# A change to a kernel

A Trainium2 kernel in Tile for eight cores. Each change is traced through the code before it is run; then its result is given, and at the end why.

## The inputs

From the reference program:

~~~python
kernel_name = 'mk_cond_seq_d2_seqx_r4_63f1ce'
~~~

The reference program's inputs, by name, type and shape, before any split over the cores:

~~~text
x: bfloat16 [64, 64, 256]
cond_256: bfloat16 [64, 64]
L0_cond_attn_gamma_w: bfloat16 [256, 64]
L0_cond_attn_beta_w: bfloat16 [256, 64]
L0_cond_W_q: bfloat16 [256, 256]
L0_cond_W_k: bfloat16 [256, 256]
L0_cond_W_v: bfloat16 [256, 256]
L0_cond_W_o: bfloat16 [256, 256]
L0_cond_attn_alpha_w: bfloat16 [256, 64]
L0_cond_ffn_gamma_w: bfloat16 [256, 64]
L0_cond_ffn_beta_w: bfloat16 [256, 64]
L0_cond_gate_w: bfloat16 [1024, 256]
L0_cond_hidden_w: bfloat16 [1024, 256]
L0_cond_out_w: bfloat16 [256, 1024]
L0_cond_out_b: bfloat16 [256]
L0_cond_ffn_alpha_w: bfloat16 [256, 64]
L1_cond_weight: bfloat16 [256]
L1_cond_bias: bfloat16 [256]
L1_cond_lin_w: bfloat16 [256, 64]
L1_cond_lin_b: bfloat16 [256]
~~~

## The kernel

This version passes the check below.

~~~python
import numpy as np
import ml_dtypes
import concourse.bass as bass
from concourse import mybir
BF = mybir.dt.bfloat16
F32 = mybir.dt.float32
ALU = mybir.AluOpType
ACTF = mybir.ActivationFunctionType
AX = mybir.AxisListType
ALL = ("core_a", "core_b", "hbm")
def input_shard_spec():
    return {"x": (ALL, None, None), "cond_256": (ALL, None)}
def kernel(tc, ins, outs):
    nc = tc.nc
    out = outs[0]
    pe, dve, act, pool, sp = nc.tensor, nc.vector, nc.scalar, nc.gpsimd, nc.sync
    tab = np.zeros((128, 160), np.float32)
    tab[:, :128] = np.eye(128)
    for p in range(128):
        tab[p, 128 + (p // 64) * 16:128 + (p // 64) * 16 + 16] = 1.0
    tab_d = nc.inline_tensor(tab.astype(ml_dtypes.bfloat16), name="ctab")
    e8 = np.zeros((8, 512), np.float32)
    for b in range(8):
        e8[b, b * 64:(b + 1) * 64] = 1.0
    e8_d = nc.inline_tensor(e8.astype(ml_dtypes.bfloat16), name="ce8")
    msk = np.zeros((128, 2), np.float32)
    for p in range(128):
        msk[p, (p // 16) % 2] = 1.0
    msk_d = nc.inline_tensor(msk, name="cmsk")
    def bc(ap, shape):
        return ap.to_broadcast(shape)
    with (
        tc.sbuf_pool(name="w", bufs=1) as W,
        tc.sbuf_pool(name="act", bufs=1) as A,
        tc.sbuf_pool(name="tmp", bufs=2) as T,
        tc.psum_pool(name="ps", bufs=4) as PM,
        tc.psum_pool(name="pss", bufs=4) as PSS,
    ):
        x_sb = A.tile([128, 4, 256], BF, name="x_sb")
        sp.dma_start(out=x_sb[:], in_=ins["x"][:, :, :].rearrange("b l d -> (b l) d").rearrange("(t p) d -> p t d", p=128))
        cst = W.tile([128, 160], BF, name="cst")
        act.dma_start(out=cst[:], in_=tab_d[:, :])
        ident = cst[:, 0:128]
        onesbd = cst[:, 128:160]
        E8 = W.tile([8, 512], BF, name="E8")
        act.dma_start(out=E8[:], in_=e8_d[:, :])
        mk = W.tile([128, 2], F32, name="mk")
        act.dma_start(out=mk[:], in_=msk_d[:, :])
        cond = W.tile([8, 64], BF, name="cond")
        act.dma_start(out=cond[:], in_=ins["cond_256"][:, :])
        wc = W.tile([128, 2, 8, 64], BF, name="wc")
        names = ["L0_cond_attn_gamma_w", "L0_cond_attn_alpha_w", "L0_cond_ffn_gamma_w", "L0_cond_ffn_alpha_w",
                 "L0_cond_attn_beta_w", "L0_cond_ffn_beta_w", "L1_cond_lin_w"]
        for i, n in enumerate(names):
            (sp if i % 2 else act).dma_start(out=wc[:, :, i, :], in_=ins[n][:, :].rearrange("(c p) t -> p c t", p=128))
        wnat = {}
        for n in ["L0_cond_W_q", "L0_cond_W_k", "L0_cond_W_v", "L0_cond_W_o"]:
            wnat[n] = W.tile([128, 2, 256], BF, name=n)
            sp.dma_start(out=wnat[n][:], in_=ins[n][:, :].rearrange("(c p) d -> p c d", p=128))
        gate_n = W.tile([128, 8, 256], BF, name="gate_n")
        sp.dma_start(out=gate_n[:], in_=ins["L0_cond_gate_w"][:, :].rearrange("(c p) d -> p c d", p=128))
        hid_n = W.tile([128, 8, 256], BF, name="hid_n")
        act.dma_start(out=hid_n[:], in_=ins["L0_cond_hidden_w"][:, :].rearrange("(c p) d -> p c d", p=128))
        ow_n = W.tile([128, 2, 1024], BF, name="ow_n")
        sp.dma_start(out=ow_n[:], in_=ins["L0_cond_out_w"][:, :].rearrange("(c p) d -> p c d", p=128))
        rows = W.tile([1, 2, 256], BF, name="rows")
        act.dma_start(out=rows[:, 0, :], in_=ins["L0_cond_out_b"][None, :])
        act.dma_start(out=rows[:, 1, :], in_=ins["L1_cond_lin_b"][None, :])
        wb = W.tile([128, 2, 256], BF, name="wb")
        pool.dma_start(out=wb[:, 0, :], in_=ins["L1_cond_weight"][:].partition_broadcast(128))
        pool.dma_start(out=wb[:, 1, :], in_=ins["L1_cond_bias"][:].partition_broadcast(128))
        one1 = W.tile([1, 128], BF, name="one1")
        pool.memset(one1[:], 1.0)
        nhalf = W.tile([128, 4], F32, name="nhalf")
        pool.memset(nhalf[:], -0.5)
        vbd = A.tile([128, 8, 8, 2, 16], BF, name="vbd")
        pool.memset(vbd[:], 0.0)
        cp = [0]
        def evac(o, i):
            cp[0] += 1
            if cp[0] % 2:
                dve.tensor_copy(out=o, in_=i)
            else:
                act.copy(out=o, in_=i)
        cond2 = W.tile([8, 2, 64], BF, name="cond2")
        for h in range(2):
            dve.tensor_copy(out=cond2[:, h, :], in_=cond[:])
        p = PM.tile([128, 512], F32, tag="mm", name="p_t")
        pe.matmul(p[:], lhsT=cond2[:].rearrange("p a b -> p (a b)"), rhs=E8[:], start=True, stop=True)
        tT = W.tile([128, 512], BF, name="tT")
        dve.tensor_copy(out=tT[:], in_=p[:])
        p = PM.tile([128, 4, 256], BF, tag="mm", name="p_wc")
        for pr in range(4):
            for c in range(2):
                if pr < 3:
                    pe.transpose(p[:, pr, c * 128:(c + 1) * 128], wc[:, c, 2 * pr:2 * pr + 2, :].rearrange("p a b -> p (a b)"), ident)
                else:
                    pe.transpose(p[0:64, pr, c * 128:(c + 1) * 128], wc[:, c, 6, :], ident)
        wcT = W.tile([128, 4, 256], BF, name="wcT")
        dve.tensor_copy(out=wcT[:, 0:3, :], in_=p[:, 0:3, :])
        dve.tensor_copy(out=wcT[0:64, 3, :], in_=p[0:64, 3, :])
        def cw(i):
            h = i % 2
            return wcT[h * 64:(h + 1) * 64, i // 2, :], tT[h * 64:(h + 1) * 64, :]
        nat = {}
        for key, i in (("g1", 0), ("a1", 1), ("g2", 2), ("a2", 3)):
            w_, t_ = cw(i)
            nat[key] = A.tile([128, 4, 256], BF, name="nat_" + key)
            for h in range(2):
                p = PM.tile([128, 2, 256], F32, tag="mm", name="p_nat")
                for j in range(2):
                    t = 2 * h + j
                    pe.matmul(p[:, j, :], lhsT=t_[:, t * 128:(t + 1) * 128], rhs=w_, start=True, stop=True)
                evac(nat[key][:, 2 * h:2 * h + 2, :], p[:])
        W2 = W.tile([128, 256], BF, name="W2")
        pool.tensor_tensor(out=W2[:], in0=wb[:, 0, :], in1=wb[:, 0, :], op=ALU.mult)
        B2 = A.tile([128, 4, 256], F32, name="B2")
        w_, t_ = cw(6)
        tar = A.tile([128, 4, 256], F32, name="tar")
        for h in range(2):
            p = PM.tile([128, 2, 256], F32, tag="mm", name="p_tar")
            for j in range(2):
                t = 2 * h + j
                pe.matmul(p[:, j, :], lhsT=t_[:, t * 128:(t + 1) * 128], rhs=w_, start=True, stop=False)
                pe.matmul(p[:, j, :], lhsT=one1[:], rhs=rows[:, 1, :], start=False, stop=True)
            act.activation(out=tar[:, 2 * h:2 * h + 2, :], in_=p[:], func=ACTF.Tanh)
        for t in range(4):
            pool.tensor_tensor(out=tar[:, t, :], in0=tar[:, t, :], in1=wb[:, 1, :], op=ALU.add)
            pool.tensor_tensor(out=tar[:, t, :], in0=tar[:, t, :], in1=wb[:, 0, :], op=ALU.mult)
            pool.tensor_tensor(out=B2[:, t, :], in0=tar[:, t, :], in1=wb[:, 1, :], op=ALU.add)
        def transpose_w(dst, src_blocks):
            n = len(src_blocks)
            for s in range(0, n, 8):
                m = min(8, n - s)
                p = PM.tile([128, 1024], BF, tag="mm", name="p_wt")
                for j in range(m):
                    pe.transpose(p[:, j * 128:(j + 1) * 128], src_blocks[s + j], ident)
                evac(dst[:, s * 128:(s + m) * 128], p[:, :m * 128])
        wT = {}
        for n in ["L0_cond_W_q", "L0_cond_W_k", "L0_cond_W_v"]:
            wT[n] = W.tile([128, 2, 256], BF, name=n + "T")
            transpose_w(wT[n][:].rearrange("p a b -> p (a b)"),
                        [wnat[n][:, oc, kc * 128:(kc + 1) * 128] for kc in range(2) for oc in range(2)])
        woT = W.tile([128, 2, 256], BF, name="woT")
        wop = W.tile([128, 2, 2, 4, 2, 16], BF, name="wop")
        for oc in range(2):
            for c in range(2):
                pool.tensor_copy(out=wop[:, oc, :, :, c, :],
                                 in_=wnat["L0_cond_W_o"][:, oc, c * 128:(c + 1) * 128].rearrange("p (r h d) -> p h r d", r=4, h=2, d=16))
        transpose_w(woT[:].rearrange("p a b -> p (a b)"),
                    [wop[:, oc, h2].rearrange("p r c d -> p (r c d)") for h2 in range(2) for oc in range(2)])
        gT = W.tile([128, 2, 1024], BF, name="gT")
        transpose_w(gT[:].rearrange("p a b -> p (a b)"),
                    [gate_n[:, oc, kc * 128:(kc + 1) * 128] for kc in range(2) for oc in range(8)])
        uT = W.tile([128, 2, 1024], BF, name="uT")
        transpose_w(uT[:].rearrange("p a b -> p (a b)"),
                    [hid_n[:, oc, kc * 128:(kc + 1) * 128] for kc in range(2) for oc in range(8)])
        owT = W.tile([128, 8, 256], BF, name="owT")
        transpose_w(owT[:].rearrange("p a b -> p (a b)"),
                    [ow_n[:, oc, kc * 128:(kc + 1) * 128] for kc in range(8) for oc in range(2)])
        def rstd_of(ss, n, inv, eps, key):
            ms = T.tile([128, n], F32, tag="ms" + key, name="ms")
            dve.tensor_scalar(out=ms[:], in0=ss, scalar1=inv, scalar2=eps, op0=ALU.mult, op1=ALU.add)
            r = T.tile([128, n], F32, tag="r" + key, name="r")
            pool.tensor_tensor(out=r[:], in0=ms[:], in1=nhalf[:, :n], op=ALU.pow)
            return r
        def ada_norm(src, tiles, gkey, bi, dst, key):
            n = len(tiles)
            ss = T.tile([128, n], F32, tag="ss" + key, name="ss")
            for j, t in enumerate(tiles):
                sq = T.tile([128, 256], BF, tag="sq" + key, name="sq")
                act.activation(out=sq[:], in_=src(t), func=ACTF.Square, accum_out=ss[:, j:j + 1])
            r = rstd_of(ss[:], n, 1.0 / 256, 1e-6, key)
            hn = T.tile([128, n, 256], BF, tag="hn" + key, name="hn")
            w_, t_ = cw(bi)
            p = PM.tile([128, 2, n * 128], F32, tag="mm", name="p_hT")
            for j, t in enumerate(tiles):
                dve.scalar_tensor_tensor(out=hn[:, j, :], in0=src(t), scalar=r[:, j:j + 1], in1=nat[gkey][:, t, :],
                                         op0=ALU.mult, op1=ALU.mult)
                for c in range(2):
                    o = p[:, c, j * 128:(j + 1) * 128]
                    pe.matmul(o, lhsT=hn[:, j, c * 128:(c + 1) * 128], rhs=ident, start=True, stop=False)
                    pe.matmul(o, lhsT=w_[:, c * 128:(c + 1) * 128], rhs=t_[:, t * 128:(t + 1) * 128], start=False, stop=True)
            evac(dst, p[:])
        h1T = A.tile([128, 2, 512], BF, name="h1T")
        x1 = A.tile([128, 4, 256], F32, name="x1")
        h2T = A.tile([128, 2, 512], BF, name="h2T")
        actT = A.tile([128, 8, 512], BF, name="actT")
        res = A.tile([128, 4, 256], BF, name="res")
        def attention(hf):
            tiles = [2 * hf, 2 * hf + 1]
            tok = slice(hf * 256, hf * 256 + 256)
            ada_norm(lambda t: x_sb[:, t, :], tiles, "g1", 4, h1T[:, :, tok], "a")
            qb = T.tile([128, 2, 4, 2, 64], BF, tag="qb", name="qb")
            kT = T.tile([128, 2, 4, 64], BF, tag="kT", name="kT")
            p = PM.tile([128, 2, 4, 64], F32, tag="mm", name="p_q")
            for c in range(2):
                for kc in range(2):
                    pe.matmul(p[:, c], lhsT=wT["L0_cond_W_q"][:, kc, c * 128:(c + 1) * 128], rhs=h1T[:, kc, tok],
                              start=kc == 0, stop=kc == 1)
            for h2 in range(2):
                if h2 == 0:
                    dve.tensor_scalar(out=qb[:, :, :, h2, :], in0=p[:], scalar1=mk[:, h2:h2 + 1], scalar2=None, op0=ALU.mult)
                else:
                    act.activation(out=qb[:, :, :, h2, :], in_=p[:], func=ACTF.Copy, scale=mk[:, h2:h2 + 1])
            p = PM.tile([128, 2, 4, 64], F32, tag="mm", name="p_k")
            for c in range(2):
                for kc in range(2):
                    pe.matmul(p[:, c], lhsT=wT["L0_cond_W_k"][:, kc, c * 128:(c + 1) * 128], rhs=h1T[:, kc, tok],
                              start=kc == 0, stop=kc == 1)
            evac(kT[:], p[:])
            p = PM.tile([128, 4, 128], F32, tag="mm", name="p_v")
            for j in range(4):
                b = hf * 4 + j
                for kc in range(2):
                    for c in range(2):
                        pe.matmul(p[c * 64:(c + 1) * 64, j, :], lhsT=h1T[:, kc, b * 64:(b + 1) * 64],
                                  rhs=wT["L0_cond_W_v"][:, kc, c * 128:(c + 1) * 128], start=kc == 0, stop=kc == 1,
                                  skip_group_check=True)
            for c in range(2):
                evac(vbd[c * 64:(c + 1) * 64, hf * 4:hf * 4 + 4, :, c, :],
                     p[c * 64:(c + 1) * 64].rearrange("p b (h d) -> p b h d", d=16))
            S = [PSS.tile([128, 4, 2, 64], F32, tag="s", name="S") for r in range(4)]
            for b in range(4):
                for c in range(2):
                    for r in range(4):
                        ps_ = slice(32 * r, 32 * r + 32)
                        pe.matmul(S[r][:, b, c, :], lhsT=qb[ps_, c, b].rearrange("p a b -> p (a b)"), rhs=kT[ps_, c, b, :],
                                  start=(b == 0 and c == 0), stop=False, tile_position=(32 * r, 0), skip_group_check=True)
            negM = T.tile([128, 4, 8], BF, tag="negM", name="negM")
            P = T.tile([128, 4, 4, 128], BF, tag="P", name="P")
            PT = T.tile([128, 4, 4, 128], BF, tag="PT", name="PT")
            for r in range(4):
                dve.tensor_reduce(out=negM[:, r, :], in_=S[r][:].rearrange("p b c k -> p (b c) k"), axis=AX.X, op=ALU.max, negate=True)
                pe.matmul(S[r][:].rearrange("p b c k -> p (b c) k"), lhsT=ident, rhs=negM[:, r, :, None].to_broadcast([128, 8, 64]),
                          start=False, stop=True, skip_group_check=True)
                act.activation(out=P[:, r], in_=S[r][:].rearrange("p b c k -> p b (c k)"), func=ACTF.Exp, scale=0.25)
            for rp in range(2):
                p = PM.tile([128, 2, 4, 128], BF, tag="mm", name="p_pt")
                for j in range(2):
                    for b in range(4):
                        pe.transpose(p[:, j, b, :], P[:, 2 * rp + j, b, :], ident)
                evac(PT[:, 2 * rp:2 * rp + 2], p[:])
            pO = PM.tile([128, 2, 4, 64], F32, tag="mm", name="p_o")
            pL = PM.tile([128, 4, 2, 64], F32, tag="mm", name="p_l")
            for b in range(4):
                for h2 in range(2):
                    for r in range(4):
                        pe.matmul(pO[32 * r:32 * r + 32, h2, b, :],
                                  lhsT=vbd[:, hf * 4 + b, 2 * r + h2].rearrange("p c d -> p (c d)"),
                                  rhs=PT[:, r, b, h2 * 64:(h2 + 1) * 64], start=True, stop=True, skip_group_check=True)
            for r in range(4):
                pe.matmul(pL[32 * r:32 * r + 32].rearrange("p a b c -> p (a b c)"), lhsT=onesbd,
                          rhs=PT[:, r].rearrange("p a b -> p (a b)"), start=True, stop=True, skip_group_check=True)
            R = T.tile([128, 4, 2, 64], F32, tag="R", name="R")
            dve.reciprocal(out=R[:], in_=pL[:])
            OT = T.tile([128, 2, 4, 64], BF, tag="OT", name="OT")
            dve.tensor_tensor(out=OT[:], in0=pO[:], in1=R[:].rearrange("p b h q -> p h b q"), op=ALU.mult)
            p = PM.tile([128, 2, 256], F32, tag="mm", name="p_wo")
            for j in range(2):
                for h2 in range(2):
                    pe.matmul(p[:, j, :], lhsT=OT[:, h2, 2 * j:2 * j + 2, :].rearrange("p a b -> p (a b)"), rhs=woT[:, h2, :],
                              start=h2 == 0, stop=h2 == 1)
            tmp = T.tile([128, 2, 256], F32, tag="t1", name="t1")
            dve.tensor_tensor(out=tmp[:], in0=p[:], in1=nat["a1"][:, tiles[0]:tiles[0] + 2, :], op=ALU.mult)
            pool.tensor_tensor(out=x1[:, tiles[0]:tiles[0] + 2, :], in0=tmp[:], in1=x_sb[:, tiles[0]:tiles[0] + 2, :], op=ALU.add)
        def ffn(hf):
            tiles = [2 * hf, 2 * hf + 1]
            tok = slice(hf * 256, hf * 256 + 256)
            ada_norm(lambda t: x1[:, t, :], tiles, "g2", 5, h2T[:, :, tok], "f")
            for hp in range(4):
                pg = PM.tile([128, 2, 256], F32, tag="mm", name="p_g")
                pu = PM.tile([128, 2, 256], F32, tag="mm", name="p_u")
                for j in range(2):
                    hc = 2 * hp + j
                    for kc in range(2):
                        pe.matmul(pg[:, j, :], lhsT=gT[:, kc, hc * 128:(hc + 1) * 128], rhs=h2T[:, kc, tok], start=kc == 0, stop=kc == 1)
                    for kc in range(2):
                        pe.matmul(pu[:, j, :], lhsT=uT[:, kc, hc * 128:(hc + 1) * 128], rhs=h2T[:, kc, tok], start=kc == 0, stop=kc == 1)
                sg = T.tile([128, 2, 256], BF, tag="sg", name="sg")
                act.activation(out=sg[:], in_=pg[:], func=ACTF.Silu)
                dve.tensor_tensor(out=actT[:, 2 * hp:2 * hp + 2, tok], in0=pu[:], in1=sg[:], op=ALU.mult)
            py = PM.tile([128, 2, 256], F32, tag="mm", name="p_y")
            for j, t in enumerate(tiles):
                for hc in range(8):
                    pe.matmul(py[:, j, :], lhsT=actT[:, hc, t * 128:(t + 1) * 128], rhs=owT[:, hc, :], start=hc == 0, stop=False)
                pe.matmul(py[:, j, :], lhsT=one1[:], rhs=rows[:, 0, :], start=False, stop=True)
            tmp = T.tile([128, 2, 256], F32, tag="t2", name="t2")
            dve.tensor_tensor(out=tmp[:], in0=py[:], in1=nat["a2"][:, tiles[0]:tiles[0] + 2, :], op=ALU.mult)
            y = T.tile([128, 2, 256], F32, tag="y", name="y")
            pool.tensor_tensor(out=y[:], in0=tmp[:], in1=x1[:, tiles[0]:tiles[0] + 2, :], op=ALU.add)
            mv = T.tile([128, 2, 2], F32, tag="mv", name="mv")
            for j in range(2):
                st = T.tile([128, 6], F32, tag="st", name="st")
                dve.bn_stats(out=st[:], in_=y[:, j, :])
                dve.bn_aggr(out=mv[:, j, :], in_=st[:])
            r = rstd_of(mv[:, :, 1], 2, 1.0, 1e-5, "l")
            for j, t in enumerate(tiles):
                n = T.tile([128, 256], F32, tag="n", name="n")
                dve.tensor_scalar(out=n[:], in0=y[:, j, :], scalar1=mv[:, j, 0:1], scalar2=r[:, j:j + 1], op0=ALU.subtract, op1=ALU.mult)
                dve.tensor_tensor(out=n[:], in0=n[:], in1=W2[:], op=ALU.mult)
                dve.tensor_tensor(out=res[:, t, :], in0=n[:], in1=B2[:, t, :], op=ALU.add)
        attention(0)
        attention(1)
        ffn(0)
        ffn(1)
        every = A.tile([128, 8, 1024], BF, name="every")
        with tc.collective(replica_groups=[list(range(8))], shared_outs=[every[:]], sems=1) as cc:
            (recv,) = cc.sems
            inc = cc.remote_dma_broadcast_einops(every[:], res[:].rearrange("p t d -> p (t d)"), remote_sem=recv, repeat="R p f -> S p R f")
            cc.wait_inc(recv, inc, acquire=[every[:]])
        of = out[:, :, :].rearrange("b l d -> (b l) d").rearrange("(r t p) d -> r p t d", r=8, p=128)
        for r in range(8):
            (sp if r % 2 else act).dma_start(out=of[r], in_=every[:, r, :].rearrange("p (t d) -> p t d", t=4))
~~~

## The check

Each version is built for the chip and then run in the instruction-level simulator with its race detector on. The run must end, and the outputs must be finite and agree with the reference within bounds. A version can fail by a data race, a semaphore race, a deadlock, NaN or inf, wrong values, a read of memory that it has not written, or a refusal by the build. The simulator fills memory that was never written with NaN and refuses most reads of bytes that still belong to an earlier tile. Tile gives a tile its slot at its first write; tiles of one tag take their slots in the order in which the code first writes them, while other ready work may be reordered; a deadlock over slots is found when the kernel is built. The race detector takes semaphore waits and drains, with what follows from them, as order. Queue order serves between TensorE's matmuls and transposes, except in the row-tile case below; on another engine it does not order a compute instruction's write after an earlier compute instruction's read, whatever the distance. It also counts as data races, when nothing orders them, two engines on one PSUM bank and 32-partition quadrant, reads included; two matmuls from different row tiles of one tiling mode into one bank and quadrant; and two Pool instructions in which different Q7 cores both read or both write the same 16 partitions, the cores being counted from each operand's start partition. A wait on an engine's compute instruction covers its earlier compute instructions. Most reads of SBUF or PSUM bytes last written under another tensor's name are refused, padding included.

## Change 1, to the kernel above

~~~diff
--- before.py
+++ after.py
@@ -14,166 +14,175 @@
     nc = tc.nc
     out = outs[0]
     pe, dve, act, pool, sp = nc.tensor, nc.vector, nc.scalar, nc.gpsimd, nc.sync
-    tab = np.zeros((128, 160), np.float32)
-    tab[:, :128] = np.eye(128)
-    for p in range(128):
-        tab[p, 128 + (p // 64) * 16:128 + (p // 64) * 16 + 16] = 1.0
-    tab_d = nc.inline_tensor(tab.astype(ml_dtypes.bfloat16), name="ctab")
-    e8 = np.zeros((8, 512), np.float32)
-    for b in range(8):
-        e8[b, b * 64:(b + 1) * 64] = 1.0
-    e8_d = nc.inline_tensor(e8.astype(ml_dtypes.bfloat16), name="ce8")
+    id_d = nc.inline_tensor(np.eye(128, dtype=np.float32).astype(ml_dtypes.bfloat16), name="cident")
     msk = np.zeros((128, 2), np.float32)
     for p in range(128):
         msk[p, (p // 16) % 2] = 1.0
     msk_d = nc.inline_tensor(msk, name="cmsk")
-    def bc(ap, shape):
-        return ap.to_broadcast(shape)
     with (
         tc.sbuf_pool(name="w", bufs=1) as W,
         tc.sbuf_pool(name="act", bufs=1) as A,
         tc.sbuf_pool(name="tmp", bufs=2) as T,
-        tc.psum_pool(name="ps", bufs=4) as PM,
         tc.psum_pool(name="pss", bufs=4) as PSS,
+        tc.psum_pool(name="psm", bufs=2) as PMM,
+        tc.psum_pool(name="psf", bufs=2) as PFL,
     ):
         x_sb = A.tile([128, 4, 256], BF, name="x_sb")
-        sp.dma_start(out=x_sb[:], in_=ins["x"][:, :, :].rearrange("b l d -> (b l) d").rearrange("(t p) d -> p t d", p=128))
-        cst = W.tile([128, 160], BF, name="cst")
-        act.dma_start(out=cst[:], in_=tab_d[:, :])
-        ident = cst[:, 0:128]
-        onesbd = cst[:, 128:160]
-        E8 = W.tile([8, 512], BF, name="E8")
-        act.dma_start(out=E8[:], in_=e8_d[:, :])
+        xv = ins["x"][:, :, :].rearrange("b l d -> (b l) d").rearrange("(t p) d -> p t d", p=128)
+        idt = W.tile([128, 128], BF, name="idt")
+        ident = idt[:, :]
+        cond2 = W.tile([8, 2, 64], BF, name="cond2")
+        wc = W.tile([128, 2, 8, 64], BF, name="wc")
         mk = W.tile([128, 2], F32, name="mk")
+        wnat = {}
+        cnames = ["L0_cond_attn_gamma_w", "L0_cond_attn_beta_w", "L0_cond_attn_alpha_w", "L0_cond_ffn_gamma_w",
+                  "L0_cond_ffn_beta_w", "L0_cond_ffn_alpha_w", "L1_cond_lin_w"]
+        def ld_c(eng, i):
+            eng.dma_start(out=wc[:, :, i, :], in_=ins[cnames[i]][:, :].rearrange("(c p) t -> p c t", p=128))
+        def ld_w(eng, n, rows_, cols):
+            wnat[n] = W.tile([128, rows_ // 128, cols], BF, name=n)
+            eng.dma_start(out=wnat[n][:], in_=ins[n][:, :].rearrange("(c p) d -> p c d", p=128))
+        act.dma_start(out=cond2[:], in_=ins["cond_256"][:, None, :].to_broadcast([8, 2, 64]))
+        sp.dma_start(out=x_sb[:, 0:2, :], in_=xv[:, 0:2, :])
+        act.dma_start(out=idt[:], in_=id_d[:, :])
+        ld_c(sp, 0)
+        ld_c(act, 1)
+        ld_w(sp, "L0_cond_W_q", 256, 256)
         act.dma_start(out=mk[:], in_=msk_d[:, :])
-        cond = W.tile([8, 64], BF, name="cond")
-        act.dma_start(out=cond[:], in_=ins["cond_256"][:, :])
-        wc = W.tile([128, 2, 8, 64], BF, name="wc")
-        names = ["L0_cond_attn_gamma_w", "L0_cond_attn_alpha_w", "L0_cond_ffn_gamma_w", "L0_cond_ffn_alpha_w",
-                 "L0_cond_attn_beta_w", "L0_cond_ffn_beta_w", "L1_cond_lin_w"]
-        for i, n in enumerate(names):
-            (sp if i % 2 else act).dma_start(out=wc[:, :, i, :], in_=ins[n][:, :].rearrange("(c p) t -> p c t", p=128))
-        wnat = {}
-        for n in ["L0_cond_W_q", "L0_cond_W_k", "L0_cond_W_v", "L0_cond_W_o"]:
-            wnat[n] = W.tile([128, 2, 256], BF, name=n)
-            sp.dma_start(out=wnat[n][:], in_=ins[n][:, :].rearrange("(c p) d -> p c d", p=128))
-        gate_n = W.tile([128, 8, 256], BF, name="gate_n")
-        sp.dma_start(out=gate_n[:], in_=ins["L0_cond_gate_w"][:, :].rearrange("(c p) d -> p c d", p=128))
-        hid_n = W.tile([128, 8, 256], BF, name="hid_n")
-        act.dma_start(out=hid_n[:], in_=ins["L0_cond_hidden_w"][:, :].rearrange("(c p) d -> p c d", p=128))
-        ow_n = W.tile([128, 2, 1024], BF, name="ow_n")
-        sp.dma_start(out=ow_n[:], in_=ins["L0_cond_out_w"][:, :].rearrange("(c p) d -> p c d", p=128))
+        ld_w(act, "L0_cond_W_k", 256, 256)
+        ld_w(sp, "L0_cond_W_v", 256, 256)
+        sp.dma_start(out=x_sb[:, 2:4, :], in_=xv[:, 2:4, :])
+        ld_c(act, 2)
+        ld_w(sp, "L0_cond_W_o", 256, 256)
+        ld_c(act, 3)
+        ld_w(sp, "L0_cond_gate_w", 1024, 256)
+        ld_c(act, 4)
+        ld_w(act, "L0_cond_hidden_w", 1024, 256)
+        ld_w(sp, "L0_cond_out_w", 256, 1024)
+        ld_c(act, 5)
+        ld_c(act, 6)
         rows = W.tile([1, 2, 256], BF, name="rows")
-        act.dma_start(out=rows[:, 0, :], in_=ins["L0_cond_out_b"][None, :])
-        act.dma_start(out=rows[:, 1, :], in_=ins["L1_cond_lin_b"][None, :])
         wb = W.tile([128, 2, 256], BF, name="wb")
+        pool.dma_start(out=rows[:, 0, :], in_=ins["L0_cond_out_b"][None, :])
+        pool.dma_start(out=rows[:, 1, :], in_=ins["L1_cond_lin_b"][None, :])
         pool.dma_start(out=wb[:, 0, :], in_=ins["L1_cond_weight"][:].partition_broadcast(128))
         pool.dma_start(out=wb[:, 1, :], in_=ins["L1_cond_bias"][:].partition_broadcast(128))
         one1 = W.tile([1, 128], BF, name="one1")
-        pool.memset(one1[:], 1.0)
         nhalf = W.tile([128, 4], F32, name="nhalf")
         pool.memset(nhalf[:], -0.5)
-        vbd = A.tile([128, 8, 8, 2, 16], BF, name="vbd")
+        pool.memset(one1[:], 1.0)
+        vbd = A.tile([128, 8, 8, 34], BF, name="vbd")
         pool.memset(vbd[:], 0.0)
-        cp = [0]
-        def evac(o, i):
-            cp[0] += 1
-            if cp[0] % 2:
+        pool.memset(vbd[0:64, :, :, 32:33], 1.0)
+        pool.memset(vbd[64:128, :, :, 33:34], 1.0)
+        def evac(o, i, e):
+            if e == "d":
                 dve.tensor_copy(out=o, in_=i)
             else:
                 act.copy(out=o, in_=i)
-        cond2 = W.tile([8, 2, 64], BF, name="cond2")
-        for h in range(2):
-            dve.tensor_copy(out=cond2[:, h, :], in_=cond[:])
-        p = PM.tile([128, 512], F32, tag="mm", name="p_t")
-        pe.matmul(p[:], lhsT=cond2[:].rearrange("p a b -> p (a b)"), rhs=E8[:], start=True, stop=True)
+        p = PFL.tile([128, 8], F32, tag="fl", name="p_t")
+        pe.matmul(p[:], lhsT=cond2[:].rearrange("p a b -> p (a b)"), rhs=idt[0:8, 0:8], start=True, stop=True)
         tT = W.tile([128, 512], BF, name="tT")
-        dve.tensor_copy(out=tT[:], in_=p[:])
-        p = PM.tile([128, 4, 256], BF, tag="mm", name="p_wc")
-        for pr in range(4):
+        dve.tensor_copy(out=tT[:].rearrange("p (b l) -> p b l", b=8), in_=p[:, :, None].to_broadcast([128, 8, 64]))
+        wcT = W.tile([128, 4, 256], BF, name="wcT")
+        def cond_pair(pr, e):
+            p = PFL.tile([128, 256], BF, tag="fl", name="p_wc")
+            k = 128 if pr < 3 else 64
             for c in range(2):
-                if pr < 3:
-                    pe.transpose(p[:, pr, c * 128:(c + 1) * 128], wc[:, c, 2 * pr:2 * pr + 2, :].rearrange("p a b -> p (a b)"), ident)
-                else:
-                    pe.transpose(p[0:64, pr, c * 128:(c + 1) * 128], wc[:, c, 6, :], ident)
-        wcT = W.tile([128, 4, 256], BF, name="wcT")
-        dve.tensor_copy(out=wcT[:, 0:3, :], in_=p[:, 0:3, :])
-        dve.tensor_copy(out=wcT[0:64, 3, :], in_=p[0:64, 3, :])
+                pe.transpose(p[0:k, c * 128:(c + 1) * 128],
+                             wc[:, c, 2 * pr:2 * pr + k // 64, :].rearrange("p a b -> p (a b)"), ident)
+            evac(wcT[0:k, pr, :], p[0:k, :], e)
         def cw(i):
             h = i % 2
             return wcT[h * 64:(h + 1) * 64, i // 2, :], tT[h * 64:(h + 1) * 64, :]
         nat = {}
-        for key, i in (("g1", 0), ("a1", 1), ("g2", 2), ("a2", 3)):
+        def make_nat(key, i, h, e):
             w_, t_ = cw(i)
-            nat[key] = A.tile([128, 4, 256], BF, name="nat_" + key)
+            if h == 0:
+                nat[key] = A.tile([128, 4, 256], BF, name="nat_" + key)
+            p = PFL.tile([128, 2, 256], F32, tag="fl", name="p_nat")
+            for j in range(2):
+                t = 2 * h + j
+                pe.matmul(p[:, j, :], lhsT=t_[:, t * 128:(t + 1) * 128], rhs=w_, start=True, stop=True)
+            evac(nat[key][:, 2 * h:2 * h + 2, :], p[:], e)
+        def transpose_w(dst, src_blocks, engs):
+            n = len(src_blocks)
+            for k, s in enumerate(range(0, n, 8)):
+                m = min(8, n - s)
+                p = PFL.tile([128, 1024], BF, tag="fl", name="p_wt")
+                for j in range(m):
+                    pe.transpose(p[:, j * 128:(j + 1) * 128], src_blocks[s + j], ident)
+                evac(dst[:, s * 128:(s + m) * 128], p[:, :m * 128], engs[k % len(engs)])
+        wT = {}
+        def make_qkv(n, e):
+            wT[n] = W.tile([128, 2, 256], BF, name=n + "T")
+            transpose_w(wT[n][:].rearrange("p a b -> p (a b)"),
+                        [wnat[n][:, oc, kc * 128:(kc + 1) * 128] for kc in range(2) for oc in range(2)], e)
+        cond_pair(0, "d")
+        make_nat("g1", 0, 0, "d")
+        make_qkv("L0_cond_W_q", "a")
+        make_qkv("L0_cond_W_k", "d")
+        make_qkv("L0_cond_W_v", "a")
+        make_nat("g1", 0, 1, "d")
+        woT = W.tile([128, 2, 256], BF, name="woT")
+        gT = W.tile([128, 2, 1024], BF, name="gT")
+        uT = W.tile([128, 2, 1024], BF, name="uT")
+        owT = W.tile([128, 8, 256], BF, name="owT")
+        W2 = W.tile([128, 256], BF, name="W2")
+        Cb = W.tile([128, 256], F32, name="Cb")
+        B2 = A.tile([128, 4, 256], F32, name="B2")
+        tar = A.tile([128, 4, 256], F32, name="tar")
+        def setup_rest():
+            cond_pair(1, "a")
+            make_nat("a1", 2, 0, "a")
+            make_nat("a1", 2, 1, "d")
+            wop = W.tile([128, 2, 2, 4, 2, 16], BF, name="wop")
+            for oc in range(2):
+                for c in range(2):
+                    pool.tensor_copy(out=wop[:, oc, :, :, c, :],
+                                     in_=wnat["L0_cond_W_o"][:, oc, c * 128:(c + 1) * 128].rearrange("p (r h d) -> p h r d", r=4, h=2, d=16))
+            transpose_w(woT[:].rearrange("p a b -> p (a b)"),
+                        [wop[:, oc, h2].rearrange("p r c d -> p (r c d)") for h2 in range(2) for oc in range(2)], "d")
+            make_nat("g2", 3, 0, "a")
+            transpose_w(gT[:].rearrange("p a b -> p (a b)"),
+                        [wnat["L0_cond_gate_w"][:, oc, kc * 128:(kc + 1) * 128] for kc in range(2) for oc in range(8)], "da")
+            transpose_w(uT[:].rearrange("p a b -> p (a b)"),
+                        [wnat["L0_cond_hidden_w"][:, oc, kc * 128:(kc + 1) * 128] for kc in range(2) for oc in range(8)], "da")
+            cond_pair(2, "d")
+            make_nat("g2", 3, 1, "a")
+            transpose_w(owT[:].rearrange("p a b -> p (a b)"),
+                        [wnat["L0_cond_out_w"][:, oc, kc * 128:(kc + 1) * 128] for kc in range(8) for oc in range(2)], "da")
+            make_nat("a2", 5, 0, "a")
+            make_nat("a2", 5, 1, "a")
+            cond_pair(3, "d")
+            pool.tensor_tensor(out=W2[:], in0=wb[:, 0, :], in1=wb[:, 0, :], op=ALU.mult)
+            pool.tensor_tensor(out=Cb[:], in0=wb[:, 0, :], in1=wb[:, 1, :], op=ALU.mult)
+            pool.tensor_tensor(out=Cb[:], in0=Cb[:], in1=wb[:, 1, :], op=ALU.add)
+            w_, t_ = cw(6)
             for h in range(2):
-                p = PM.tile([128, 2, 256], F32, tag="mm", name="p_nat")
+                p = PFL.tile([128, 2, 256], F32, tag="fl", name="p_tar")
                 for j in range(2):
                     t = 2 * h + j
-                    pe.matmul(p[:, j, :], lhsT=t_[:, t * 128:(t + 1) * 128], rhs=w_, start=True, stop=True)
-                evac(nat[key][:, 2 * h:2 * h + 2, :], p[:])
-        W2 = W.tile([128, 256], BF, name="W2")
-        pool.tensor_tensor(out=W2[:], in0=wb[:, 0, :], in1=wb[:, 0, :], op=ALU.mult)
-        B2 = A.tile([128, 4, 256], F32, name="B2")
-        w_, t_ = cw(6)
-        tar = A.tile([128, 4, 256], F32, name="tar")
-        for h in range(2):
-            p = PM.tile([128, 2, 256], F32, tag="mm", name="p_tar")
-            for j in range(2):
-                t = 2 * h + j
-                pe.matmul(p[:, j, :], lhsT=t_[:, t * 128:(t + 1) * 128], rhs=w_, start=True, stop=False)
-                pe.matmul(p[:, j, :], lhsT=one1[:], rhs=rows[:, 1, :], start=False, stop=True)
-            act.activation(out=tar[:, 2 * h:2 * h + 2, :], in_=p[:], func=ACTF.Tanh)
-        for t in range(4):
-            pool.tensor_tensor(out=tar[:, t, :], in0=tar[:, t, :], in1=wb[:, 1, :], op=ALU.add)
-            pool.tensor_tensor(out=tar[:, t, :], in0=tar[:, t, :], in1=wb[:, 0, :], op=ALU.mult)
-            pool.tensor_tensor(out=B2[:, t, :], in0=tar[:, t, :], in1=wb[:, 1, :], op=ALU.add)
-        def transpose_w(dst, src_blocks):
-            n = len(src_blocks)
-            for s in range(0, n, 8):
-                m = min(8, n - s)
-                p = PM.tile([128, 1024], BF, tag="mm", name="p_wt")
-                for j in range(m):
-                    pe.transpose(p[:, j * 128:(j + 1) * 128], src_blocks[s + j], ident)
-                evac(dst[:, s * 128:(s + m) * 128], p[:, :m * 128])
-        wT = {}
-        for n in ["L0_cond_W_q", "L0_cond_W_k", "L0_cond_W_v"]:
-            wT[n] = W.tile([128, 2, 256], BF, name=n + "T")
-            transpose_w(wT[n][:].rearrange("p a b -> p (a b)"),
-                        [wnat[n][:, oc, kc * 128:(kc + 1) * 128] for kc in range(2) for oc in range(2)])
-        woT = W.tile([128, 2, 256], BF, name="woT")
-        wop = W.tile([128, 2, 2, 4, 2, 16], BF, name="wop")
-        for oc in range(2):
-            for c in range(2):
-                pool.tensor_copy(out=wop[:, oc, :, :, c, :],
-                                 in_=wnat["L0_cond_W_o"][:, oc, c * 128:(c + 1) * 128].rearrange("p (r h d) -> p h r d", r=4, h=2, d=16))
-        transpose_w(woT[:].rearrange("p a b -> p (a b)"),
-                    [wop[:, oc, h2].rearrange("p r c d -> p (r c d)") for h2 in range(2) for oc in range(2)])
-        gT = W.tile([128, 2, 1024], BF, name="gT")
-        transpose_w(gT[:].rearrange("p a b -> p (a b)"),
-                    [gate_n[:, oc, kc * 128:(kc + 1) * 128] for kc in range(2) for oc in range(8)])
-        uT = W.tile([128, 2, 1024], BF, name="uT")
-        transpose_w(uT[:].rearrange("p a b -> p (a b)"),
-                    [hid_n[:, oc, kc * 128:(kc + 1) * 128] for kc in range(2) for oc in range(8)])
-        owT = W.tile([128, 8, 256], BF, name="owT")
-        transpose_w(owT[:].rearrange("p a b -> p (a b)"),
-                    [ow_n[:, oc, kc * 128:(kc + 1) * 128] for kc in range(8) for oc in range(2)])
-        def rstd_of(ss, n, inv, eps, key):
-            ms = T.tile([128, n], F32, tag="ms" + key, name="ms")
-            dve.tensor_scalar(out=ms[:], in0=ss, scalar1=inv, scalar2=eps, op0=ALU.mult, op1=ALU.add)
+                    pe.matmul(p[:, j, :], lhsT=t_[:, t * 128:(t + 1) * 128], rhs=w_, start=True, stop=False)
+                    pe.matmul(p[:, j, :], lhsT=one1[:], rhs=rows[:, 1, :], start=False, stop=True)
+                act.activation(out=tar[:, 2 * h:2 * h + 2, :], in_=p[:], func=ACTF.Tanh)
+                for t in (2 * h, 2 * h + 1):
+                    pool.tensor_tensor(out=tar[:, t, :], in0=tar[:, t, :], in1=wb[:, 0, :], op=ALU.mult)
+                    pool.tensor_tensor(out=B2[:, t, :], in0=tar[:, t, :], in1=Cb[:], op=ALU.add)
+        def rstd_of(ms, n, eps, key):
             r = T.tile([128, n], F32, tag="r" + key, name="r")
-            pool.tensor_tensor(out=r[:], in0=ms[:], in1=nhalf[:, :n], op=ALU.pow)
+            pool.scalar_tensor_tensor(out=r[:], in0=ms, scalar=eps, in1=nhalf[:, :n], op0=ALU.add, op1=ALU.pow)
             return r
-        def ada_norm(src, tiles, gkey, bi, dst, key):
+        def ada_norm(src, tiles, gkey, bi, dst, key, e):
             n = len(tiles)
             ss = T.tile([128, n], F32, tag="ss" + key, name="ss")
             for j, t in enumerate(tiles):
                 sq = T.tile([128, 256], BF, tag="sq" + key, name="sq")
-                act.activation(out=sq[:], in_=src(t), func=ACTF.Square, accum_out=ss[:, j:j + 1])
-            r = rstd_of(ss[:], n, 1.0 / 256, 1e-6, key)
+                act.activation(out=sq[:], in_=src(t), func=ACTF.Square, scale=0.0625, accum_out=ss[:, j:j + 1])
+            r = rstd_of(ss[:], n, 1e-6, key)
             hn = T.tile([128, n, 256], BF, tag="hn" + key, name="hn")
             w_, t_ = cw(bi)
-            p = PM.tile([128, 2, n * 128], F32, tag="mm", name="p_hT")
+            p = PMM.tile([128, 2, n * 128], F32, tag="mm", name="p_hT")
             for j, t in enumerate(tiles):
                 dve.scalar_tensor_tensor(out=hn[:, j, :], in0=src(t), scalar=r[:, j:j + 1], in1=nat[gkey][:, t, :],
                                          op0=ALU.mult, op1=ALU.mult)
@@ -181,35 +190,46 @@
                     o = p[:, c, j * 128:(j + 1) * 128]
                     pe.matmul(o, lhsT=hn[:, j, c * 128:(c + 1) * 128], rhs=ident, start=True, stop=False)
                     pe.matmul(o, lhsT=w_[:, c * 128:(c + 1) * 128], rhs=t_[:, t * 128:(t + 1) * 128], start=False, stop=True)
-            evac(dst, p[:])
+            evac(dst, p[:], e)
         h1T = A.tile([128, 2, 512], BF, name="h1T")
-        x1 = A.tile([128, 4, 256], F32, name="x1")
         h2T = A.tile([128, 2, 512], BF, name="h2T")
+        t1 = A.tile([128, 4, 256], BF, name="t1")
         actT = A.tile([128, 8, 512], BF, name="actT")
         res = A.tile([128, 4, 256], BF, name="res")
+        x1p = {}
         def attention(hf):
             tiles = [2 * hf, 2 * hf + 1]
             tok = slice(hf * 256, hf * 256 + 256)
-            ada_norm(lambda t: x_sb[:, t, :], tiles, "g1", 4, h1T[:, :, tok], "a")
+            ada_norm(lambda t: x_sb[:, t, :], tiles, "g1", 1, h1T[:, :, tok], "a", "a")
+            yield
             qb = T.tile([128, 2, 4, 2, 64], BF, tag="qb", name="qb")
             kT = T.tile([128, 2, 4, 64], BF, tag="kT", name="kT")
-            p = PM.tile([128, 2, 4, 64], F32, tag="mm", name="p_q")
+            p = PMM.tile([128, 2, 4, 64], F32, tag="mm", name="p_q")
             for c in range(2):
                 for kc in range(2):
                     pe.matmul(p[:, c], lhsT=wT["L0_cond_W_q"][:, kc, c * 128:(c + 1) * 128], rhs=h1T[:, kc, tok],
                               start=kc == 0, stop=kc == 1)
-            for h2 in range(2):
-                if h2 == 0:
-                    dve.tensor_scalar(out=qb[:, :, :, h2, :], in0=p[:], scalar1=mk[:, h2:h2 + 1], scalar2=None, op0=ALU.mult)
-                else:
-                    act.activation(out=qb[:, :, :, h2, :], in_=p[:], func=ACTF.Copy, scale=mk[:, h2:h2 + 1])
-            p = PM.tile([128, 2, 4, 64], F32, tag="mm", name="p_k")
+            dve.tensor_scalar(out=qb[:, :, :, 0, :], in0=p[:], scalar1=mk[:, 0:1], scalar2=None, op0=ALU.mult)
+            act.activation(out=qb[:, :, :, 1, :], in_=p[:], func=ACTF.Copy, scale=mk[:, 1:2])
+            p = PMM.tile([128, 2, 4, 64], F32, tag="mm", name="p_k")
             for c in range(2):
                 for kc in range(2):
                     pe.matmul(p[:, c], lhsT=wT["L0_cond_W_k"][:, kc, c * 128:(c + 1) * 128], rhs=h1T[:, kc, tok],
                               start=kc == 0, stop=kc == 1)
-            evac(kT[:], p[:])
-            p = PM.tile([128, 4, 128], F32, tag="mm", name="p_v")
+            evac(kT[:], p[:], "a")
+            yield
+            S = [PSS.tile([128, 4, 2, 64], F32, tag="s", name="S") for r in range(4)]
+            for b in range(4):
+                for c in range(2):
+                    for r in range(4):
+                        ps_ = slice(32 * r, 32 * r + 32)
+                        pe.matmul(S[r][:, b, c, :], lhsT=qb[ps_, c, b].rearrange("p a b -> p (a b)"), rhs=kT[ps_, c, b, :],
+                                  start=True, stop=True, tile_position=(32 * r, 0), skip_group_check=True)
+            negM = T.tile([128, 4, 4, 2], BF, tag="negM", name="negM")
+            PT = T.tile([128, 4, 4, 128], BF, tag="PT", name="PT")
+            for r in range(4):
+                dve.tensor_reduce(out=negM[:, r], in_=S[r][:], axis=AX.X, op=ALU.max, negate=True)
+            p = PMM.tile([128, 4, 128], F32, tag="mm", name="p_v")
             for j in range(4):
                 b = hf * 4 + j
                 for kc in range(2):
@@ -218,59 +238,63 @@
                                   rhs=wT["L0_cond_W_v"][:, kc, c * 128:(c + 1) * 128], start=kc == 0, stop=kc == 1,
                                   skip_group_check=True)
             for c in range(2):
-                evac(vbd[c * 64:(c + 1) * 64, hf * 4:hf * 4 + 4, :, c, :],
-                     p[c * 64:(c + 1) * 64].rearrange("p b (h d) -> p b h d", d=16))
-            S = [PSS.tile([128, 4, 2, 64], F32, tag="s", name="S") for r in range(4)]
-            for b in range(4):
-                for c in range(2):
+                evac(vbd[c * 64:(c + 1) * 64, hf * 4:hf * 4 + 4, :, c * 16:(c + 1) * 16],
+                     p[c * 64:(c + 1) * 64].rearrange("p b (h d) -> p b h d", d=16), "a")
+            yield
+            for r in range(4):
+                ST = PSS.tile([128, 4, 128], F32, tag="s", name="ST")
+                ps_ = slice(32 * r, 32 * r + 32)
+                for b in range(4):
+                    for c in range(2):
+                        pe.matmul(ST[c * 64:(c + 1) * 64, b, :], lhsT=kT[ps_, c, b, :],
+                                  rhs=qb[ps_, c, b].rearrange("p a b -> p (a b)"),
+                                  start=b == 0, stop=False, tile_position=(32 * r, 64 * c), skip_group_check=True)
+                for b in range(4):
+                    for c in range(2):
+                        pe.matmul(ST[c * 64:(c + 1) * 64, b, :], lhsT=negM[:, r, b, c:c + 1].to_broadcast([128, 64]),
+                                  rhs=ident, start=False, stop=b == 3, tile_position=(0, 64 * c), skip_group_check=True)
+                act.activation(out=PT[:, r], in_=ST[:], func=ACTF.Exp, scale=0.25)
+            yield
+            OT = T.tile([128, 2, 4, 64], BF, tag="OT", name="OT")
+            pT = PMM.tile([128, 4, 128], BF, tag="mm", name="p_ot")
+            for j in range(2):
+                pO = PMM.tile([128, 2, 4, 34], F32, tag="mm", name="p_o")
+                for bb in range(2):
+                    b = 2 * j + bb
                     for r in range(4):
-                        ps_ = slice(32 * r, 32 * r + 32)
-                        pe.matmul(S[r][:, b, c, :], lhsT=qb[ps_, c, b].rearrange("p a b -> p (a b)"), rhs=kT[ps_, c, b, :],
-                                  start=(b == 0 and c == 0), stop=False, tile_position=(32 * r, 0), skip_group_check=True)
-            negM = T.tile([128, 4, 8], BF, tag="negM", name="negM")
-            P = T.tile([128, 4, 4, 128], BF, tag="P", name="P")
-            PT = T.tile([128, 4, 4, 128], BF, tag="PT", name="PT")
-            for r in range(4):
-                dve.tensor_reduce(out=negM[:, r, :], in_=S[r][:].rearrange("p b c k -> p (b c) k"), axis=AX.X, op=ALU.max, negate=True)
-                pe.matmul(S[r][:].rearrange("p b c k -> p (b c) k"), lhsT=ident, rhs=negM[:, r, :, None].to_broadcast([128, 8, 64]),
-                          start=False, stop=True, skip_group_check=True)
-                act.activation(out=P[:, r], in_=S[r][:].rearrange("p b c k -> p b (c k)"), func=ACTF.Exp, scale=0.25)
-            for rp in range(2):
-                p = PM.tile([128, 2, 4, 128], BF, tag="mm", name="p_pt")
-                for j in range(2):
-                    for b in range(4):
-                        pe.transpose(p[:, j, b, :], P[:, 2 * rp + j, b, :], ident)
-                evac(PT[:, 2 * rp:2 * rp + 2], p[:])
-            pO = PM.tile([128, 2, 4, 64], F32, tag="mm", name="p_o")
-            pL = PM.tile([128, 4, 2, 64], F32, tag="mm", name="p_l")
-            for b in range(4):
-                for h2 in range(2):
-                    for r in range(4):
-                        pe.matmul(pO[32 * r:32 * r + 32, h2, b, :],
-                                  lhsT=vbd[:, hf * 4 + b, 2 * r + h2].rearrange("p c d -> p (c d)"),
-                                  rhs=PT[:, r, b, h2 * 64:(h2 + 1) * 64], start=True, stop=True, skip_group_check=True)
-            for r in range(4):
-                pe.matmul(pL[32 * r:32 * r + 32].rearrange("p a b c -> p (a b c)"), lhsT=onesbd,
-                          rhs=PT[:, r].rearrange("p a b -> p (a b)"), start=True, stop=True, skip_group_check=True)
-            R = T.tile([128, 4, 2, 64], F32, tag="R", name="R")
-            dve.reciprocal(out=R[:], in_=pL[:])
-            OT = T.tile([128, 2, 4, 64], BF, tag="OT", name="OT")
-            dve.tensor_tensor(out=OT[:], in0=pO[:], in1=R[:].rearrange("p b h q -> p h b q"), op=ALU.mult)
-            p = PM.tile([128, 2, 256], F32, tag="mm", name="p_wo")
+                        for h2 in range(2):
+                            pe.matmul(pO[64 * h2:64 * h2 + 64, bb, r, :], lhsT=PT[:, r, b, h2 * 64:(h2 + 1) * 64],
+                                      rhs=vbd[:, hf * 4 + b, 2 * r + h2, :], start=True, stop=True, skip_group_check=True)
+                R = T.tile([128, 2, 4, 2], F32, tag="R", name="R")
+                dve.reciprocal(out=R[:], in_=pO[:, :, :, 32:34])
+                On = T.tile([128, 2, 4, 2, 16], BF, tag="On", name="On")
+                for bb in range(2):
+                    dve.tensor_tensor(out=On[:, bb], in0=pO[:, bb, :, 0:32].rearrange("p r (c d) -> p r c d", c=2),
+                                      in1=R[:, bb, :, :, None].to_broadcast([128, 4, 2, 16]), op=ALU.mult)
+                for bb in range(2):
+                    pe.transpose(pT[:, 2 * j + bb, :], On[:, bb].rearrange("p r c d -> p (r c d)"), ident)
+            evac(OT[:], pT[:].rearrange("p b (h q) -> p h b q", h=2), "a")
+            yield
+            p = PMM.tile([128, 2, 256], F32, tag="mm", name="p_wo")
             for j in range(2):
                 for h2 in range(2):
                     pe.matmul(p[:, j, :], lhsT=OT[:, h2, 2 * j:2 * j + 2, :].rearrange("p a b -> p (a b)"), rhs=woT[:, h2, :],
                               start=h2 == 0, stop=h2 == 1)
-            tmp = T.tile([128, 2, 256], F32, tag="t1", name="t1")
-            dve.tensor_tensor(out=tmp[:], in0=p[:], in1=nat["a1"][:, tiles[0]:tiles[0] + 2, :], op=ALU.mult)
-            pool.tensor_tensor(out=x1[:, tiles[0]:tiles[0] + 2, :], in0=tmp[:], in1=x_sb[:, tiles[0]:tiles[0] + 2, :], op=ALU.add)
+            ts = slice(tiles[0], tiles[0] + 2)
+            dve.tensor_tensor(out=t1[:, ts, :], in0=p[:], in1=nat["a1"][:, ts, :], op=ALU.mult)
+            q = PMM.tile([128, 2, 256], F32, tag="mm", name="x1p")
+            pe.matmul(q[:], lhsT=ident, rhs=x_sb[:, ts, :], start=True, stop=False)
+            pe.matmul(q[:], lhsT=ident, rhs=t1[:, ts, :], start=False, stop=True)
+            x1p[hf] = q
+            yield
+            ada_norm(lambda t: x1p[hf][:, t - 2 * hf, :], tiles, "g2", 4, h2T[:, :, tok], "f", "a")
         def ffn(hf):
             tiles = [2 * hf, 2 * hf + 1]
+            ts = slice(tiles[0], tiles[0] + 2)
             tok = slice(hf * 256, hf * 256 + 256)
-            ada_norm(lambda t: x1[:, t, :], tiles, "g2", 5, h2T[:, :, tok], "f")
             for hp in range(4):
-                pg = PM.tile([128, 2, 256], F32, tag="mm", name="p_g")
-                pu = PM.tile([128, 2, 256], F32, tag="mm", name="p_u")
+                pg = PSS.tile([128, 2, 256], F32, tag="s", name="p_g")
+                pu = PSS.tile([128, 2, 256], F32, tag="s", name="p_u")
                 for j in range(2):
                     hc = 2 * hp + j
                     for kc in range(2):
@@ -280,30 +304,42 @@
                 sg = T.tile([128, 2, 256], BF, tag="sg", name="sg")
                 act.activation(out=sg[:], in_=pg[:], func=ACTF.Silu)
                 dve.tensor_tensor(out=actT[:, 2 * hp:2 * hp + 2, tok], in0=pu[:], in1=sg[:], op=ALU.mult)
-            py = PM.tile([128, 2, 256], F32, tag="mm", name="p_y")
+            yield
+            py = PFL.tile([128, 2, 256], F32, tag="fl", name="p_y")
             for j, t in enumerate(tiles):
                 for hc in range(8):
                     pe.matmul(py[:, j, :], lhsT=actT[:, hc, t * 128:(t + 1) * 128], rhs=owT[:, hc, :], start=hc == 0, stop=False)
                 pe.matmul(py[:, j, :], lhsT=one1[:], rhs=rows[:, 0, :], start=False, stop=True)
-            tmp = T.tile([128, 2, 256], F32, tag="t2", name="t2")
-            dve.tensor_tensor(out=tmp[:], in0=py[:], in1=nat["a2"][:, tiles[0]:tiles[0] + 2, :], op=ALU.mult)
-            y = T.tile([128, 2, 256], F32, tag="y", name="y")
-            pool.tensor_tensor(out=y[:], in0=tmp[:], in1=x1[:, tiles[0]:tiles[0] + 2, :], op=ALU.add)
+            t2 = T.tile([128, 2, 256], BF, tag="t2", name="t2")
+            dve.tensor_tensor(out=t2[:], in0=py[:], in1=nat["a2"][:, ts, :], op=ALU.mult)
+            y = PMM.tile([128, 2, 256], F32, tag="mm", name="p_yy")
+            pe.matmul(y[:], lhsT=ident, rhs=x_sb[:, ts, :], start=True, stop=False)
+            pe.matmul(y[:], lhsT=ident, rhs=t1[:, ts, :], start=False, stop=False)
+            pe.matmul(y[:], lhsT=ident, rhs=t2[:], start=False, stop=True)
             mv = T.tile([128, 2, 2], F32, tag="mv", name="mv")
             for j in range(2):
                 st = T.tile([128, 6], F32, tag="st", name="st")
                 dve.bn_stats(out=st[:], in_=y[:, j, :])
                 dve.bn_aggr(out=mv[:, j, :], in_=st[:])
-            r = rstd_of(mv[:, :, 1], 2, 1.0, 1e-5, "l")
+            r = rstd_of(mv[:, :, 1], 2, 1e-5, "l")
             for j, t in enumerate(tiles):
-                n = T.tile([128, 256], F32, tag="n", name="n")
-                dve.tensor_scalar(out=n[:], in0=y[:, j, :], scalar1=mv[:, j, 0:1], scalar2=r[:, j:j + 1], op0=ALU.subtract, op1=ALU.mult)
-                dve.tensor_tensor(out=n[:], in0=n[:], in1=W2[:], op=ALU.mult)
-                dve.tensor_tensor(out=res[:, t, :], in0=n[:], in1=B2[:, t, :], op=ALU.add)
-        attention(0)
-        attention(1)
-        ffn(0)
-        ffn(1)
+                z = T.tile([128, 256], F32, tag="z", name="z")
+                dve.scalar_tensor_tensor(out=z[:], in0=y[:, j, :], scalar=mv[:, j, 0:1], in1=W2[:], op0=ALU.subtract, op1=ALU.mult)
+                dve.scalar_tensor_tensor(out=res[:, t, :], in0=z[:], scalar=r[:, j:j + 1], in1=B2[:, t, :], op0=ALU.mult, op1=ALU.add)
+        def run(*gens):
+            live = list(gens)
+            while live:
+                live = [g for g in live if next(g, StopIteration) is not StopIteration]
+        a0, a1 = attention(0), attention(1)
+        next(a0)
+        next(a0)
+        next(a0)
+        next(a1)
+        setup_rest()
+        run(a0)
+        run(a1)
+        run(ffn(0))
+        run(ffn(1))
         every = A.tile([128, 8, 1024], BF, name="every")
         with tc.collective(replica_groups=[list(range(8))], shared_outs=[every[:]], sems=1) as cc:
             (recv,) = cc.sems
~~~

### Trace

1. Hunks in order.
 - Tables: `ctab` and `ce8` go; `cident` arrives.
 - Pools: `ps` (4) becomes `psm` (2, tag "mm") and `psf` (2, tag "fl"); `pss` keeps 4 (tag "s").
 - Loads: condition weights reordered in `cnames`, `cond2` loaded by a broadcast DMA, `rows` moved to Pool.
 - `vbd` becomes `[128, 8, 8, 34]` with two memsets of ones.
 - `tT`, `cond_pair`, `make_nat`, `setup_rest`: setup is split up and uses PFL.
 - `rstd_of`: one Pool op, with the 1/256 moved into Square's scale.
 - Attention: generator; transposed scores `ST` recomputed, row sums taken from `vbd` columns 32 and 33, `On` transposed.
 - `x1` and `y` are summed in PSUM; the final norm is refactored; a driver of `next` and `run` is added.

2. PSUM space. Each tile is at most one bank: `p_wt` is 1024 × 2 = 2048 bytes, `S` 4·2·64·4 = 2048, `pO` 2·4·34·4 = 1088. 4 + 2 + 2 = 8 banks, exactly what exists.

3. Indices of conditions. Pair 0 holds attn gamma (0) and beta (1), pair 1 attn alpha (2) and ffn gamma (3), pair 2 ffn beta (4) and ffn alpha (5), and pair 3 only lin (6). Uses are `make_nat("g1", 0…)`, `"a1", 2`, `"g2", 3`, `"a2", 5`, `ada_norm` with 1 and 4, and `cw(6)`. All match. For pair 3, k = 64, so `wc[:, c, 6:7, :]` is read; slot 7 is never written and never read. `cw(6)` reads partitions 0–63 of `wcT[:, 3]`, which `evac(wcT[0:k, pr, :]…)` writes.

4. `tT`. `lhsT=cond2` is [8,128] and `rhs=idt[0:8, 0:8]`, giving `p[128,8]` = cond per sample, doubled over the halves. The copy broadcasts each over 64 tokens, the same content that `E8` made. Both operands come from DMAs under their own names.

5. `vbd` memsets. `pool.memset(vbd[:], 0.0)`, then `vbd[0:64, :, :, 32:33]` and `vbd[64:128, :, :, 33:34]`. Does the third race? Its cores count from partition 64, so core 0 covers 64–79, which core 4 covered in the full memset. The bytes overlap, so this is a write after write on one tile, which Tile tracks and for which it generates semaphores; the wait also covers the earlier `nhalf` and `one1` memsets. A later Pool op such as `r` writes partition 64 from core 4 into other bytes. Its data waits are for `nhalf` and for Square's `ss`, and neither names the third memset. The Trainium skill's GPSIMD page describes the hazard as stale bytes that another core wrote, and no byte is shared here. If the detector counts partitions alone, this pair would be a race unless something orders it. It stays the open risk.

6. Writers of `vbd`. ACT evacuates into columns 0–15 on partitions 0–63 and 16–31 on 64–127, waiting on the full memset. Columns 32 and 33 keep 1 on their own half and 0 on the other. All 34 columns are written before `pO` reads them.

7. `S` now uses `start=True` for each of 8 blocks in a bank. Each clears bits, not data, and nothing accumulates there. Row tile 32r goes only to `S[r]`, so no bank receives two row tiles.

8. `ST`, r = 0, 1, …, 3. Slot: `S` filled the four "s" slots, and `ST` r takes a slot freed by the `tensor_reduce` of `S[r]`. At b=0, c=0 the start clears quadrants 0 and 1; c=1 clears 2 and 3. b=1..3 without start find clear bits and overwrite. Next come `negM` matmuls at `(0, 64 * c)`: K=128, out[m,n] = Σ negM[k]·I[k,n] = negM[n], with n = (h2,q), the partition index of `S`. They add, since bits are set. Are these different row tiles in one bank? The first set is 32-row mode, all at row 32r; the second is 128-row mode. The counted fault is between different row tiles of one mode, so this closes. `act.activation` with Exp then reads the whole bank, all 512 columns written.

9. `pO`. PT's partitions are (c,k), its columns (h2,q). `lhsT=PT[:, r, b, h2*64…]` with `rhs=vbd[:, b, 2r+h2, :]` gives out[q] in partitions 64·h2, columns (c,d) plus the two sums. The reciprocal of columns 32:34 broadcasts over d per c. Shapes are [128,4,2,16] on both inputs, one in PSUM and one in SBUF. The transpose puts (r,c,d) on partitions and (h2,q) in the free dimension; the evacuation permutes to `OT[h2,b,q]`. `wop` still orders rows as (r,c,d) per h2. Correct.

10. "mm" slots, two. First writes: `p_o`(0) in A, `p_ot` in B, `p_o`(1) in A after `On` of j=0 has read it, whose releases do not depend on `p_ot`. Then `p_wo`, `x1p`, `p_hT`: `p_hT` needs `p_wo`'s slot, freed by the `t1` multiply. The next half's `p_q` follows the release of `x1p` by its Squares and `hn` ops. In the driver `next(a1)` runs only `ada_norm` between `p_v` and `p_o`; each of those is evacuated at once. No cycle.

11. Two engines on one bank. `x1p` is read by ACT's Squares, then by DVE's `hn`; `r` needs all of `ss`, so DVE follows both Squares. `p_q` is read by DVE and ACT, and the Tile bank tracker serializes a same-bank pair. `y` is read only by DVE.

12. Pool operands. `pool.scalar_tensor_tensor` reads `ss` or `mv[:, :, 1]` and `nhalf`, all in SBUF: (ms + eps)^-0.5. Square with scale 0.0625 sums x²/256. The engine may not touch PSUM and does not. The Trainium skill does not say that this opcode is missing on Pool.

13. Final algebra. B2 was (tar+b)·w+b = tar·w + (w·b+b), and `Cb` is w·b+b. `z` = (y−mean)·w², then ·r + B2. The same values. `y` sums x, `t1`, `t2` by three identity matmuls of N = 512; t1 and t2 are rounded to bf16, a small change beside the bf16 output.

14. Setup order. `setup_rest` runs before `run(a0)` reaches `woT`, `nat["a1"]` and `nat["g2"]`, and before the FFN reads `gT`, `uT`, `owT`. "fl" tiles are each evacuated before the slot after next. The generators yield None, which is not `StopIteration`, so `run` goes on to each end.

15. Weighing. No deadlock, unwritten read or wrong index was found. The riskiest new accesses are the `ST` bank, which two tiling modes write (closed by one row tile of each mode per bank, `ps_ = slice(32 * r, 32 * r + 32)` for the 32-row mode), and the memset starting at partition 64, whose byte overlap is a tracked dependency. The latter leaves a chance of a Pool data race. The forecast is a pass.

Verdict before the run: it passes the check (chance of passing: 66 in 100).

### Result

The version was refused by the build.

~~~text
ValueError: I-215: Engine Pool is invalid for TensorScalarPtr instruction. Must be DVE. A scalar_tensor_tensor runs only on the Vector engine (DVE), and the compiler refuses the program. Use nc.vector.scalar_tensor_tensor
~~~

## Trying a fix

The message refuses a `scalar_tensor_tensor` on Pool: it lowers to TensorScalarPtr, which must run on DVE. The only such call is in the changed `rstd_of`, `pool.scalar_tensor_tensor(out=r[:], in0=ms, scalar=eps, ...)`, which step 12 accepted; the others are on `dve`. The change fused the eps addition and the power into it. A repair can supply (ms + eps)^-0.5 in forms the passing kernel used: `dve.tensor_scalar` adds eps, `pool.tensor_tensor` raises to -0.5. The 1/256 stays in Square. Step 5 also left a second placement on Pool open: the memset at `vbd[64:128, :, :, 33:34]` counts core 0 on partitions 64-79, where full-height Pool writes use core 4. That memset goes to DVE too.

~~~diff
--- before.py
+++ after.py
@@ -75,5 +75,5 @@
         pool.memset(vbd[:], 0.0)
         pool.memset(vbd[0:64, :, :, 32:33], 1.0)
-        pool.memset(vbd[64:128, :, :, 33:34], 1.0)
+        dve.memset(vbd[64:128, :, :, 33:34], 1.0)
         def evac(o, i, e):
             if e == "d":
@@ -170,7 +170,9 @@
                     pool.tensor_tensor(out=tar[:, t, :], in0=tar[:, t, :], in1=wb[:, 0, :], op=ALU.mult)
                     pool.tensor_tensor(out=B2[:, t, :], in0=tar[:, t, :], in1=Cb[:], op=ALU.add)
-        def rstd_of(ms, n, eps, key):
+        def rstd_of(ss, n, eps, key):
+            ms = T.tile([128, n], F32, tag="ms" + key, name="ms")
+            dve.tensor_scalar(out=ms[:], in0=ss, scalar1=eps, scalar2=None, op0=ALU.add)
             r = T.tile([128, n], F32, tag="r" + key, name="r")
-            pool.scalar_tensor_tensor(out=r[:], in0=ms, scalar=eps, in1=nhalf[:, :n], op0=ALU.add, op1=ALU.pow)
+            pool.tensor_tensor(out=r[:], in0=ms[:], in1=nhalf[:, :n], op=ALU.pow)
             return r
         def ada_norm(src, tiles, gkey, bi, dst, key, e):
~~~

No `scalar_tensor_tensor` is left on Pool, and the add and the power take forms that the passing kernel built. The new `ms` tiles hold at most two floats per partition and use SBUF only. DVE's memset overlaps the full Pool memset in bytes, so it waits for it, and all remaining Pool operands start at partition 0. The build stopped early, so a fault in the `ST` bank, the broadcast DMA or the slots may still show. Chance of passing: 77 in 100.

The patched version passed the check.

The pass confirms that the build takes the split `rstd_of` and that no fault shows behind it in the simulator; the patched version was not run on a chip. The patch cures the fault and gives up the one-instruction form: the add of `eps` is back on DVE. The need of the move of the `vbd[64:128, :, :, 33:34]` memset is not proven.

## Why change 1 failed

The deciding rule comes from the message alone: a `scalar_tensor_tensor` is accepted only when DVE issues it. Operand memory, shapes and values play no part. All six uses of `rstd_of`, four through `ada_norm` and two in `ffn`, carried the refused form. Before the change the scalar step stood on DVE, and Pool got only a two-tensor power, which it takes.

On a chip. The build refuses this version, so no program exists and nothing reaches a chip.

The trace in hindsight. Step 12 looked at the deciding line, checked that its operands lie in SBUF and that the formula is right, and then accepted the opcode on Pool although no printed line or message shows it accepted there. The printed code gave a warning: the removed `rstd_of` split the work between `dve.tensor_scalar` and `pool.tensor_tensor`, every other `scalar_tensor_tensor` is issued from `dve`, and no Pool line of the earlier kernel uses that form. That points to the line without stating the rule, which only the message gives.

Step 15 ranked the `ST` bank and the memset at partition 64 as riskiest and never listed the engine change. The patched version keeps the two-mode writes of `ST` and passed. It moves the memset to DVE, so the printed runs leave open whether the Pool memset would have been reported. Step 5 also left open whether partitions alone count, although the check answers it: different Q7 cores that both write the same 16 partitions race when nothing orders them, whether or not they share bytes.

To carry over. When a change fuses a two-operation step into one `scalar_tensor_tensor`, check the issuing engine as well as the operands: the build accepts that instruction only on DVE, while `tensor_tensor` with `ALU.pow` passed on Pool here.
